# A change to a kernel

A Trainium2 kernel in raw Bass. Each change is traced through the code before it is run; then its result is given, and at the end why.

## The inputs

The reference program's inputs, by name, type and shape:

~~~text
x: float32 [16, 64, 256]
ctx_2048: float32 [16, 64, 256]
mask_BxSxS2_ff0: float32 [16, 64, 64]
g_xattn: float32 [2]
g_ffn: float32 [2]
L0_xattn_Wq: float32 [256, 256]
L0_xattn_bq: float32 [256]
L0_xattn_Wk: float32 [256, 256]
L0_xattn_bk: float32 [256]
L0_xattn_Wv: float32 [256, 256]
L0_xattn_bv: float32 [256]
L0_ffn_w_gate: float32 [1024, 256]
L0_ffn_w_up: float32 [1024, 256]
L0_ffn_w_down: float32 [256, 1024]
L0_ffn_ln_weight: float32 [1024]
L1_xattn_ln_w: float32 [256]
L1_xattn_ln_b: float32 [256]
L1_xattn_wq: float32 [2048, 256]
L1_xattn_wq_scale: float32 []
L1_xattn_q_in_scale: float32 [256]
L1_xattn_wqx: float32 [2048, 256]
L1_xattn_wqx_scale: float32 []
L1_xattn_qx_in_scale: float32 [256]
L1_xattn_wk: float32 [1024, 256]
L1_xattn_wk_scale: float32 []
L1_xattn_k_in_scale: float32 [256]
L1_xattn_wv: float32 [1024, 256]
L1_xattn_wv_scale: float32 []
L1_xattn_v_in_scale: float32 [256]
L1_xattn_w_kv_x: float32 [2048, 256]
L1_xattn_qln_w: float32 [128]
L1_xattn_qln_b: float32 [128]
L1_xattn_kln_w: float32 [128]
L1_xattn_kln_b: float32 [128]
L1_xattn_qxln_w: float32 [128]
L1_xattn_qxln_b: float32 [128]
L1_xattn_kxln_w: float32 [128]
L1_xattn_kxln_b: float32 [128]
L1_xattn_wproj: float32 [256, 4096]
L1_xattn_proj_w_scale: float32 []
L1_xattn_proj_in_scale: float32 []
L1_xattn_proj_smooth: float32 [4096]
L1_ffn_W1: float32 [7, 256, 256]
L1_ffn_Wg: float32 [7, 256, 256]
L1_ffn_W2: float32 [7, 256, 256]
L1_ffn_Ws1: float32 [256, 256]
L1_ffn_Wsg: float32 [256, 256]
L1_ffn_Ws2: float32 [256, 256]
L1_ffn_gate_w: float32 [256, 7]
L1_ffn_gate_b: float32 [7]
L1_ffn_biases: float32 [7]
~~~

## The kernel

This version passes the check below. Parts that the changes do not touch are left out, as marked.

~~~python
from contextlib import ExitStack, contextmanager
import concourse.bass as bass
from concourse import mybir
F32 = mybir.dt.float32
F32R = mybir.dt.float32r
BF16 = mybir.dt.bfloat16
U16 = mybir.dt.uint16
ALU = mybir.AluOpType
ACT = mybir.ActivationFunctionType
AX = mybir.AxisListType
P = 128
BATCH, SEQ, E = 16, 64, 256
TOK = BATCH * SEQ
TILES = TOK // P
KT = E // P
ST = 4
GROUPS = TILES // ST
INNER = 1024
HEADS, KV, D = 16, 8, 128
EXPERTS, TOP_K = 7, 3
MAGIC = 1.5 * 2.0 ** 23
FP8_MAX = 448.0
FP8_NORMAL = 2.0 ** -6
FP8_LIFT = 24.0
# ... lines 25 to 30 left out
def phase_semaphores(nc):
    taken = []
    def take(name):
        taken.append(nc.alloc_semaphore(name=name))
        return taken[-1]
# ... lines 36 to 38 left out
def flamingo_program(nc, t):
    ctx = ExitStack()
    with ctx:
        def sb(name, shape, dt=F32):
            return ctx.enter_context(nc.sbuf_tensor(name, shape, dt))
        k = {
            "x": sb("x_res", [P, TILES, E]),
            "ident": sb("ident", [P, P]),
            "identb": sb("identb", [P, P], BF16),
            "ones": sb("ones", [P, P]),
# ... lines 49 to 54 stand in the diff
            own = PassWeights(nc, left, k, slots, [("q", 0), ("q", 1), ("q", 2), ("q", 3), ("k", 0), ("k", 1), ("v", 0), ("v", 1)], range(8), False)
            ctx = PassWeights(nc, left, k, slots, [("q", 1), ("q", 2), ("q", 3), ("q", 0)], [8] * 4, True)
            own_out = OutputWeights(nc, "c", [w[:] for w in slots.p_hi], [w[:] for w in slots.p_lo], slots.p_lo_at, 0)
            freed = (2, 3, 5, 6)
            ctx_out = OutputWeights(nc, "x", *([w[i][:].rearrange("p c (h f) -> p (c h) f", f=E) for i in freed] for w in (slots.hi, slots.lo)),
                                    [slots.lo_at[i] for i in freed], HEADS * D)
            k["kvx"] = nc.dram_tensor("kvx_rows", (TILES, P, 2 * KV * D), F32, kind="Internal").ap()
# ... lines 62 to 67 stand in the diff
    CH = 512
    COUNT = 9
    def __init__(self, nc, c):
# ... lines 71 to 73 left out
        self.hi, self.hi_at = each("w_hi", self.COUNT, [P, KT, self.CH])
        self.lo, self.lo_at = each("w_lo", self.COUNT, [P, KT, self.CH])
        self.p_hi, self.p_hi_at = each("p_hi", 4, [P, 4, E])
        self.p_lo, self.p_lo_at = each("p_lo", 4, [P, 4, E])
class PassWeights:
    CH = 512
    def __init__(self, nc, c, k, slots, kinds, places, cross):
        self.nc, self.k, self.cross, self.kinds = nc, k, cross, kinds
        L = self.L = "x" if cross else "c"
        def sb(name, shape, dt=F32):
            return c.enter_context(nc.sbuf_tensor(f"{L}_{name}", shape, dt))
# ... lines 85 to 90 left out
    def semaphores(self, take):
# ... lines 92 to 95 left out
        self.hi_done, self.lo_done = take(f"{L}_hi_done"), take(f"{L}_lo_done")
# ... lines 97 to 111 left out
    def load(self, sp, t, n):
        kind, i = self.kinds[n]
        source = {"q": "L1_wqxT" if self.cross else "L1_wqT", "k": "L1_wkT", "v": "L1_wvT"}[kind]
        sp.dma_start(self.raw[n][:], t[source][:, i * self.CH:(i + 1) * self.CH].rearrange("(c p) f -> p c f", p=P)).then_inc(self.loaded[n], 16)
    def scale(self, dve):
        V = self.nc.vector
        kinds = 1 if self.cross else 3
        dve.wait_ge(self.small, 16 * (2 * kinds + 7))
        for n in range(kinds):
            V.tensor_scalar(self.sc[:, n, :], self.insc[:, n, :], self.wsc[:, n:n + 1], None, ALU.mult).then_inc(self.scales, 1)
        V.reciprocal(self.ismooth[:], self.smooth[:]).then_inc(self.scales, 1)
        V.tensor_tensor(self.coef[:, 0:1], self.pscale[:, 0:1], self.pscale[:, 1:2], ALU.mult).then_inc(self.scales, 1)
        dve.wait_ge(self.scales, kinds + 2)
        V.tensor_tensor(self.coef[:, 1:2], self.coef[:, 0:1], self.k["gate"][:, 1:2], ALU.mult).then_inc(self.scales, 1)
        self.scaled = kinds + 3
    def mean(self, dve, n):
        V, s = self.nc.vector, self.sums[:, n, :]
        dve.wait_ge(self.loaded[n], 16)
        V.tensor_reduce(s, self.raw[n][:].rearrange("p c (h d) -> p (c h) d", d=D), AX.X, ALU.add).then_inc(self.sum_done, 1)
        dve.wait_ge(self.sum_done, self.centred_count(n))
        V.tensor_scalar(s, s, 1.0 / D, None, ALU.mult).then_inc(self.mean_done, 1)
    def centre(self, pool, n):
        pool.wait_ge(self.mean_done, self.centred_count(n))
        heads = self.raw[n][:].rearrange("p c (h d) -> p (c h) d", d=D)
        self.nc.gpsimd.tensor_tensor(heads, heads, bcast(self.sums[:, n, :], 2, D), ALU.subtract).then_inc(self.centred, 1)
    def high(self, act, n):
        kind = self.kinds[n][0]
        if kind in "qk":
            act.wait_ge(self.centred, self.centred_count(n))
        else:
            act.wait_ge(self.loaded[n], 16)
        act.wait_ge(self.scales, 4 if self.cross else 6)
# ... lines 144 to 151 stand in the diff
        last.then_inc(self.lo_done, 1)
class OutputWeights:
    CH = 512
    def __init__(self, nc, L, hi, lo, lo_at, first):
        self.nc, self.L, self.hi, self.lo, self.first = nc, L, hi, lo, first
        self.raw = [nc.alloc_sbuf_tensor_at(f"{L}_praw{i}", [P, 4, E], F32, offset=lo_at[i]) for i in range(4)]
    def semaphores(self, take):
        self.loaded = [take(f"{self.L}_p_loaded{i}") for i in range(4)]
        self.hi_done, self.lo_done = take(f"{self.L}_phi_done"), take(f"{self.L}_plo_done")
    def load(self, sp, t, i):
        at = self.first + i * self.CH
        sp.dma_start(self.raw[i][:], t["L1_wprojT"][at:at + self.CH, :].rearrange("(h d) f -> d h f", d=D)).then_inc(self.loaded[i], 16)
    def high(self, act, i):
        act.wait_ge(self.loaded[i], 16)
        self.nc.scalar.activation(self.hi[i], self.raw[i][:], ACT.Copy).then_inc(self.hi_done, 1)
    def low(self, pool, i):
        pool.wait_ge(self.hi_done, i + 1)
        self.nc.gpsimd.tensor_tensor(self.lo[i], self.raw[i][:], self.hi[i].bitcast(F32), ALU.subtract).then_inc(self.lo_done, 1)
class Experts:
    NE, X, N = EXPERTS + 1, EXPERTS, ST * P
    MATS = ("L1_W1", "L1_Wg", "L1_W2")
    RING, SETS = 4, 3
    UNITS = [(0, 0), (1, 0), (2, 0), (0, 1), (1, 1), (2, 1)] + [(e, s) for e in range(3, EXPERTS + 1) for s in range(GROUPS)]
    def __init__(self, nc, c, take, k, slots, qkT_at, banks, outputs):
        self.nc, self.k = nc, k
        def sb(name, shape, dt=F32):
            return c.enter_context(nc.sbuf_tensor("m_" + name, shape, dt))
        def over(name, shape, at, dt=F32):
            return nc.alloc_sbuf_tensor_at("m_" + name, shape, dt, offset=at)
        KB, N, X, NE = 1024, self.N, self.X, self.NE
# ... lines 182 to 190 left out
        self.silu, self.h = over("silu", [P, KT, N], qkT_at), over("h", [P, KT, N], qkT_at + 4 * KB)
# ... lines 192 to 214 left out
    def load(self, sp, t, i):
        e, m = divmod(i, 3)
        if i >= self.RING:
            sp.wait_ge(self.q["w_lo_done"], i - self.RING + 1)
        flat = t[self.MATS[m]].rearrange("x k f -> (x k) f")[e * E:(e + 1) * E, :]
        sp.dma_start(self.raw[i % self.RING][:], flat.rearrange("(c p) f -> p c f", p=P)).then_inc(self.raw_loaded[i % self.RING], 16)
# ... lines 221 to 230 left out
    def high(self, act, i):
        e, m = divmod(i, 3)
        act.wait_ge(self.raw_loaded[i % self.RING], 16 * (i // self.RING + 1))
        if e >= self.SETS:
            act.wait_ge(self.q["y_done"], self.last_unit(e - self.SETS) + 1)
        self.nc.scalar.activation(self.w_hi[e % self.SETS][m][:], self.raw[i % self.RING][:], ACT.Copy).then_inc(self.q["w_hi_done"], 1)
    def low(self, pool, i):
        e, m = divmod(i, 3)
        pool.wait_ge(self.q["w_hi_done"], i + 1)
        self.nc.gpsimd.tensor_tensor(self.w_lo[e % self.SETS][m][:], self.raw[i % self.RING][:], self.w_hi[e % self.SETS][m][:].bitcast(F32),
                                     ALU.subtract).then_inc(self.q["w_lo_done"], 1)
    def moments(self, dve, j):
        V, q, u = self.nc.vector, self.q, j % 2
# ... lines 244 to 298 left out
        V, q, r = self.nc.vector, self.q, slice(s * ST, (s + 1) * ST)
# ... lines 300 to 307 left out
    def route(self, dve, s):
        V, q, X, r = self.nc.vector, self.q, self.X, slice(s * ST, (s + 1) * ST)
# ... lines 310 to 319 left out
        other, own = bcast(bp, 2, X), bcast(bp, 3, X)
# ... lines 321 to 355 left out
    def product(self, n, f, m):
        e, s = self.UNITS[n]
        w_hi, w_lo, N, dst = self.w_hi[e % self.SETS][m], self.w_lo[e % self.SETS][m], self.N, self.first[f][m]
# ... lines 359 to 365 left out
    def down(self, pe, n):
        e, s = self.UNITS[n]
        w_hi, w_lo = self.w_hi[e % self.SETS][2], self.w_lo[e % self.SETS][2]
        pe.wait_ge(self.q["hlo_done"], n * KT + KT)
        if n > 0:
            pe.wait_ge(self.q["x_done"], n * ST)
        for j in range(ST):
            out = self.out[j // 2][:, (j % 2) * E:(j % 2 + 1) * E]
            for f in range(KT):
                hi, lo = self.h_hi[n % 2][:, f, j * P:(j + 1) * P], self.h_lo[n % 2][:, f, j * P:(j + 1) * P]
                self.nc.tensor.matmul(out, hi, w_hi[:, f, :], start=f == 0, stop=False)
                self.nc.tensor.matmul(out, hi, w_lo[:, f, :], start=False, stop=False)
                last = self.nc.tensor.matmul(out, lo, w_hi[:, f, :], start=False, stop=f == KT - 1)
        last.then_inc(self.q["y_done"], 1)
# ... lines 380 to 401 left out
    def add(self, dve, n):
# ... lines 403 to 409 left out
class Norms:
    def __init__(self, nc, c, take, k):
        def sb(name, shape):
            return c.enter_context(nc.sbuf_tensor("ln_" + name, shape, F32))
# ... lines 414 to 420 left out
        V, u = self.nc.vector, n % 2
# ... lines 422 to 439 left out
class Ternary:
    def __init__(self, nc, c, take, k, values, raw, wsum):
        def sb(name, shape, dt=F32):
            return c.enter_context(nc.sbuf_tensor("tern_" + name, shape, dt))
        self.nc, self.k, self.values, self.raw, self.wsum = nc, k, values, raw, wsum
        self.colsum, self.mean, self.inverse = sb("colsum", [P, 3]), sb("mean", [P, 3]), sb("inverse", [P, 3])
# ... lines 446 to 459 left out
    def means(self, dve):
        dve.wait_ge(self.wsum_done, 1)
        self.nc.vector.tensor_scalar(self.mean[:], self.wsum[:, 0:3], 1.0 / (E * INNER), QUANT_EPS, ALU.mult, ALU.max).then_inc(self.mean_done, 1)
        dve.wait_ge(self.mean_done, 1)
        self.nc.vector.reciprocal(self.inverse[:], self.mean[:]).then_inc(self.inverse_done, 1)
    def scale(self, act, n):
# ... lines 466 to 468 left out
    def clip(self, dve, n):
        V = self.nc.vector
        dve.wait_ge(self.scaled, n + 1)
        V.tensor_scalar(self.values[n][:], self.raw[n][:], MAGIC, 1.0, ALU.subtract, ALU.min).then_inc(self.clipped, 1)
        dve.wait_ge(self.clipped, n + 1)
        V.tensor_scalar(self.values[n][:], self.values[n][:], -1.0, None, ALU.max).then_inc(self.rounded, 1)
def front(nc, t, k, weights, slots):
    with phase_semaphores(nc) as take, ExitStack() as c:
        FC = INNER // P
        N = ST * P
        W = 4 * KT
        UNITS = GROUPS * W
        def sb(name, shape, dt=F32):
            return c.enter_context(nc.sbuf_tensor("f_" + name, shape, dt))
        def over(name, shape, at, dt=F32):
            return nc.alloc_sbuf_tensor_at("f_" + name, shape, dt, offset=at)
        KB = 1024
        at = {}
# ... lines 487 to 492 left out
        lnw = over("lnw", [P, INNER], slots.lo_at[8])
        values = [placed("values", [P, KT * INNER], BF16)] + [sb(f"values{n}", [P, KT * INNER], BF16) for n in (1, 2)]
        xn = sb("xn", [P, GROUPS, ST, E])
        xq, xqT = sb("xq", [P, GROUPS, ST, E], BF16), placed("xqT", [P, GROUPS, KT, N], BF16)
        h = placed("h", [P, GROUPS, ST, INNER])
        silu = placed("silu", [P, 2, 512])
        junk = sb("junk", [P, INNER], BF16)
        hq, hT = placed("hq", [P, ST, INNER], BF16), over("hT", [P, 2, FC, P], slots.hi_at[8], BF16)
        gate_raw, bq, bk = sb("gate_raw", [P, 4]), sb("bq", [P, KT]), sb("bk", [P, KT])
# ... lines 502 to 508 stand in the diff
        v = [over("v0", [P, ST, E], slots.hi_at[8]), over("v1", [P, ST, E], at["xqT"])]
        pT = over("pT", [P, GROUPS, ST, P], at["silu"])
        wq, wk, wv = (over(n, [P, KT, E], xq_at + 2 * KB * i) for i, n in enumerate(("wq", "wk", "wv")))
        mask, s_ = over("mask", [P, TILES, SEQ], xq_at + 6 * KB), over("s", [P, GROUPS, ST, SEQ], xq_at + 8 * KB)
        bv, probs = over("bv", [P, E], xq_at + 10 * KB), over("probs", [P, GROUPS, ST, P], xq_at + 12 * KB)
        raw = [over(f"raw{n}", [P, KT * INNER], at["h"] + 8 * KB * n) for n in range(3)]
        CH, KC = 512, 2 * KV * D // 512
        ctxT = over("ctxT", [P, KT, TOK], slots.p_hi_at[0])
        kept = over("kept", [P, 4, CH], slots.p_hi_at[2])
        w_ctx = over("w_ctx", [P, KC, KT, CH], slots.p_lo_at[0])
        ctx_sums = sb("ctx_sums", [P, 2, 8])
        PRODUCTS = [(tile, chunk) for chunk in (2, 3, 0, 1) for tile in range(TILES)]
        EARLY = 16
# ... lines 522 to 528 stand in the diff
        gp, up, yp = bank[2:4], bank[4:6], bank[0:2]
        tpx, tph = bank[6][:].bitcast(BF16), [bank[6][:].bitcast(BF16), bank[7][:].bitcast(BF16)]
        tq = [bank[2:4], bank[2:4]]
        ln = Norms(nc, c, take, k)
        tern = Ternary(nc, c, take, k, values, raw, bank[7])
# ... lines 534 to 549 left out
        weights.semaphores(take)
# ... lines 551 to 627 left out
        def _(dve):
# ... lines 629 to 706 left out
            def hidden_integer(s, j):
                i = s * ST + j
                dve.wait_ge(q["hr_done"], i + 1)
                if s > 0:
                    dve.wait_ge(q["hturned"], i + 1 - ST)
                V.tensor_scalar(hq[:, j, :], h[:, s, j, :], MAGIC, None, ALU.subtract).then_inc(q["hq_done"], 1)
            def add_ffn(s):
                for j in range(ST):
                    tile, i = k["x"][:, s * ST + j, :], s * ST + j
                    dve.wait_ge(q["y_done"], i + 1)
                    V.scalar_tensor_tensor(tile, yp[i % 2][:, 0:E], od[:, s, j:j + 1], tile, ALU.mult, ALU.add).then_inc(q["ffn_done"], 1)
                dve.wait_ge(q["ffn_done"], s * ST + ST)
# ... lines 719 to 723 left out
            def round_two(u0):
                two = (u0, u0 + 1)
                for u in two:
                    dve.wait_ge(q["over_done"], u + 1)
                    V.tensor_scalar(yb[:, u % RING, :], yb[:, u % RING, :], FP8_MAX, -FP8_MAX, ALU.min, ALU.max).then_inc(q["clipped"], 1)
                for u in two:
                    dve.wait_ge(q["clipped"], u + 1)
                    V.tensor_scalar(kb[:, u % 2, :].bitcast(U16), yb[:, u % RING, :].bitcast(U16), 0x7F80, None, ALU.bitwise_and).then_inc(q["power_done"], 1)
                for u in two:
                    dve.wait_ge(q["power_done"], u + 1)
                    V.tensor_scalar(kb[:, u % 2, :], kb[:, u % 2, :], FP8_NORMAL, FP8_LIFT, ALU.max, ALU.mult).then_inc(q["lift_done"], 1)
                for u in two:
                    dve.wait_ge(q["lift_done"], u + 1)
                    V.tensor_tensor(big[:, u % 2, :], yb[:, u % RING, :], kb[:, u % 2, :], ALU.add).then_inc(q["big_done"], 1)
                for u in two:
                    s, w = u // W, u % W
                    dve.wait_ge(q["big_done"], u + 1)
                    V.tensor_tensor(k["xq"][:, w // KT, w % KT, s * N:(s + 1) * N], big[:, u % 2, :], kb[:, u % 2, :], ALU.subtract)
# ... lines 742 to 802 left out
            hidden_integer(0, 0)
            hidden(1, 5)
            hidden_integer(0, 1)
            hidden(1, 6)
            hidden_integer(0, 2)
            hidden(1, 7)
            hidden_integer(0, 3)
            hidden_largest(1, 0)
# ... lines 811 to 838 stand in the diff
            def keep_tokens(s):
                act.wait_ge(q["turned"], s + 1)
                for c_ in range(KT):
                    A.activation(anT[:, s, c_, :], tp[c_][:], ACT.Copy).then_inc(q["xnT_done"], 1)
            def keep_qk(s, n):
                dst, bias = ((qT, bq), (kT, bk))[n]
                for f in range(KT):
                    act.wait_ge(q["qk_done"], s * 4 + n * 2 + f + 1)
                    A.activation(dst[:, s, f, :], qk[f][:], ACT.Identity, bias=bias[:, f:f + 1]).then_inc(q["qk_kept"], 1)
            def exponent(s):
                act.wait_ge(q["sub_done"], s + 1)
                for b in range(2):
                    rows = slice(b * SEQ, (b + 1) * SEQ)
                    A.activation(probs[rows, s, :, b * SEQ:(b + 1) * SEQ], s_[rows, s], ACT.Exp).then_inc(q["exp_done"], 1)
            def keep_probs(s):
                act.wait_ge(q["pT_turned"], s + 1)
                A.activation(pT[:, s], tp[0][:].rearrange("p (n m) -> p n m", n=ST), ACT.Copy).then_inc(q["pT_kept"], 1)
            def keep_integers(s):
                act.wait_ge(q["xturned"], s + 1)
                A.activation(xqT[:, s].rearrange("p c m -> p (c m)"), tpx, ACT.Copy).then_inc(q["xqT_done"], 1)
            def gated(s, n):
# ... lines 860 to 865 left out
                A.activation(silu[:, i % 2, :], gp[i % 2][:], ACT.Silu, scale=dg[:, s, n // 2:n // 2 + 1]).then_inc(q["silu_done"], 1)
            def square(s, j):
# ... lines 868 to 871 left out
                A.activation(junk[:], h[:, s, j, :], ACT.Square, accum_out=ssq[:, s, j:j + 1]).then_inc(q["ssq_done"], 1)
            def round_hidden(s, j):
                act.wait_ge(q["hs_done"], s + 1)
                A.activation(h[:, s, j, :], h[:, s, j, :], ACT.Identity, scale=hs[:, s, j:j + 1], bias=k["magic"][:, 0:1]).then_inc(q["hr_done"], 1)
            def keep_hidden(s, j):
                i = s * ST + j
                act.wait_ge(q["hturned"], i + 1)
                if i >= 2:
                    act.wait_ge(q["y_done"], i - 1)
                A.activation(hT[:, i % 2].rearrange("p c m -> p (c m)"), tph[i % 2], ACT.Copy).then_inc(q["hT_done"], 1)
            def keep_context(e):
                act.wait_ge(q["ctx_done"], e + 1)
                if e >= 4:
                    act.wait_ge(stored[e % 4], 16 * (e // 4))
                A.activation(kept[:, e % 4, :], context_bank(e)[:], ACT.Copy).then_inc(q["ctx_kept"], 1)
            def weigh_tokens(s):
                act.wait_ge(q["ln_loaded"], 96)
                act.wait_ge(q["qturned"], s + 1)
                for c_ in range(KT):
                    A.activation(lnT[s][:, c_, :], tq[s][c_][:], ACT.Identity, bias=lb[:, c_:c_ + 1],
                                 scale=lw[:, c_:c_ + 1]).then_inc(q["lnT_done"], 1)
            def over_scale(u):
                s, w = u // W, u % W
                act.wait_ge(q["ins_done"], 1)
                act.wait_ge(q["lnT_done"], s * KT + w % KT + 1)
                if u >= RING:
                    act.wait_ge(q["big_done"], u - RING + 1)
                A.activation(yb[:, u % RING, :], lnT[s][:, w % KT, :], ACT.Copy, scale=inv[:, w:w + 1]).then_inc(q["over_done"], 1)
# ... lines 900 to 905 left out
            A.activation(k["gate"][:], gate_raw[:], ACT.Tanh).then_inc(q["gate_made"], 1)
# ... lines 907 to 934 left out
            for n in range(2 * ST):
                gated(1, n)
                keep_context(8 + n)
                if n == 1:
                    weights.high(act, 4)
                if n % 2 == 1 and n > 1:
                    square(1, n // 2 - 1)
# ... lines 942 to 968 stand in the diff
            T = nc.tensor
# ... lines 970 to 1004 left out
            def turn_probs(s):
                pe.wait_ge(q["exp_done"], s * 2 + 2)
                if s == 0:
                    pe.wait_ge(q["xnT_done"], GROUPS * KT)
# ... lines 1009 to 1045 left out
            def turn_hidden(s, j):
                i = s * ST + j
                pe.wait_ge(q["hq_done"], i + 1)
                if i == 0:
                    pe.wait_ge(q["xqT_done"], GROUPS)
                elif i == 1:
                    pe.wait_ge(tern.mean_done, 1)
                else:
                    pe.wait_ge(q["hT_done"], i - 1)
                for c_ in range(FC):
                    last = T.transpose(tph[i % 2][:, c_ * P:(c_ + 1) * P], hq[:, j, c_ * P:(c_ + 1) * P], k["identb"][:])
                last.then_inc(q["hturned"], 1)
            def down(s, j):
                i = s * ST + j
                pe.wait_ge(q["hT_done"], i + 1)
                if i == 0:
                    pe.wait_ge(tern.rounded, 3)
                    pe.wait_ge(q["ctx_kept"], EARLY)
                if i >= 2:
                    pe.wait_ge(q["ffn_done"], i - 1)
                for c_ in range(FC):
                    last = T.matmul(yp[i % 2][:, 0:E], hT[:, i % 2, c_, :], wd[:, c_, :], start=c_ == 0, stop=c_ == FC - 1)
                last.then_inc(q["y_done"], 1)
            def context(e):
                tile, chunk = PRODUCTS[e]
                if e == 0:
                    pe.wait_ge(q["ctx_loaded"], 16)
                    pe.wait_ge(q["pT_kept"], GROUPS)
                if e % TILES == 0:
                    pe.wait_ge(q[f"wctx_loaded{chunk}"], 16)
                    if chunk < 2:
                        pe.wait_ge(q["ccentred"], chunk + 1)
                if e == EARLY:
                    pe.wait_ge(q["h_done"], GROUPS * 2 * ST)
                elif e >= 2:
                    pe.wait_ge(q["ctx_kept"], e - 1)
                for c_ in range(KT):
                    last = T.matmul(context_bank(e)[:], ctxT[:, c_, tile * P:(tile + 1) * P], w_ctx[:, chunk, c_, :], start=c_ == 0, stop=c_ == KT - 1)
                last.then_inc(q["ctx_done"], 1)
            def turn_normed(s):
                if s > 0:
                    pe.wait_ge(q["lnT_done"], s * KT)
                for j in range(ST):
                    pe.wait_ge(ln.normed, (2 * GROUPS + s) * ST + j + 1)
# ... lines 1090 to 1109 left out
            context(0)
            for n in range(2 * ST):
# ... lines 1112 to 1114 left out
                context(1 + n)
            for n in range(2 * ST):
                gate_up(1, n)
# ... lines 1118 to 1139 stand in the diff
        def sb(name, shape, dt=F32):
            return c.enter_context(nc.sbuf_tensor(f"g_{name}", shape, dt))
        def ps(name):
            return c.enter_context(nc.psum_tensor(f"g_{name}", [P, 512], F32))
# ... lines 1144 to 1160 left out
        cat = sb("cat", [P, 2, 2 * GH, P], F32R)
        proj = [ps("proj0"), ps("proj1"), ps("proj2")]
# ... lines 1163 to 1168 stand in the diff
        UNITS = len(moe.UNITS)
        CHUNKS = (("k", 0), ("q", 0), ("q", 1), ("k", 1), ("q", 2), ("q", 3), ("v", 0), ("v", 1))
# ... lines 1171 to 1174 left out
        TURN_BANK, PROBS_BANK = (0, 0, 1, 1, 0, 1), (1, 0)
        CTX_PLACE = {0: 8, 1: 4, 2: 0, 3: 1}
# ... lines 1177 to 1186 stand in the diff
            return n >= TILES
        def weights(n):
            return ctx if cross(n) else own
        def projected(n, i):
            if not cross(n):
                return n * 8 + i + 1
            return TILES * 8 + (n - TILES) * NP + (1, 2, 4, 5).index(i) + 1
        def bank(n, i):
            return proj[CTX_BANK[i] if cross(n) else OWN_BANK[i]]
        def after_scale(eng, n, i):
# ... lines 1197 to 1202 left out
            else:
                eng.wait_ge(q["qn_done"], n * NP + (1, 2, 4, 5).index(i) + 1)
        def measured(n, i):
            return n * NN + i if not cross(n) else TILES * NN + (n - TILES) * NP + (1, 2, 4, 5).index(i)
        def measured_before(eng, n, i):
            at = measured(n, i) - 2
            if at >= TILES * NN:
                n, i = TILES + (at - TILES * NN) // NP, (1, 2, 4, 5)[at % NP]
                eng.wait_ge(q["qn_done"], n * NP + (1, 2, 4, 5).index(i) + 1)
            elif at >= 0:
# ... lines 1213 to 1215 left out
        with nc.Block() as block:
            @block.sync
            def _(sp):
                def norm_keys(n):
# ... lines 1220 to 1232 stand in the diff
                    sp.wait_ge(ctx.lo_done, n)
# ... lines 1234 to 1241 stand in the diff
                    sp.dma_start(kraw[i][:], k["kvx"][n - TILES, :, i * CH:(i + 1) * CH]).then_inc(k_loaded[i], 16)
                def back(m, after):
                    sp.wait_ge(q["qkv_done"], projected(TILES - 1, after))
                    place = CTX_PLACE[m]
                    sp.dma_start(slots.hi[place][:].bitcast(F32), k["wx"][m - 1, 0]).then_inc(q[f"back{m}"], 16)
                    sp.dma_start(slots.lo[place][:].bitcast(F32), k["wx"][m - 1, 1]).then_inc(q[f"back{m}"], 16)
                sp.wait_ge(q["hi_stored"], 16 * 3)
# ... lines 1249 to 1271 left out
                for i in range(TILES, 3 * moe.NE):
                    moe.load(sp, t, i)
                moe.store(sp, t, slice(0, ST), (UNITS - 1) * ST)
                moe.store(sp, t, slice(ST, ST + 2), UNITS * ST - 2)
                moe.store(sp, t, slice(ST + 2, TILES), UNITS * ST)
                sp.wait_ge(moe.q["stored"], 16 * 3)
            @block.gpsimd
            def _(pool):
                G = nc.gpsimd
# ... lines 1281 to 1286 stand in the diff
                def rstd(n, i):
                    at = measured(n, i)
# ... lines 1289 to 1291 left out
                def key_rstd(n):
                    heads = slice(n * KV, (n + 1) * KV)
                    pool.wait_ge(q["kve_done"], n + 1)
                    G.tensor_tensor(krs[:, heads], kve[:, heads], k["half"][:, 0:KV], ALU.pow).then_inc(q["krs_done"], 1)
                def normalise(n, h):
                    e3 = ex[:, h, :].rearrange("p (g s) -> p g s", s=SEQ)
                    pool.wait_ge(q["rec_done"], n * 2 + h + 1)
                    G.tensor_tensor(e3, e3, bcast(rc[:, h, :], 2, SEQ), ALU.mult).then_inc(q["pn_done"], 1)
                def fp8(n, h):
# ... lines 1301 to 1303 left out
                    G.tensor_tensor(cat[:, h].rearrange("p h (b s) -> p b h s", b=2), yb[:, h, :].rearrange("p (b h s) -> p b h s", b=2, s=SEQ),
                                    kb[:, h, :].rearrange("p (b h s) -> p b h s", b=2, s=SEQ), ALU.subtract).then_inc(q["cat_done"], 1)
                def ahead(n):
# ... lines 1307 to 1313 left out
                    rstd(n, 2)
                    rstd(n, 3)
# ... lines 1316 to 1322 stand in the diff
                    if not cross(m):
                        rstd(m, 0)
# ... lines 1325 to 1330 stand in the diff
                        ctx_out.low(pool, 2 * (n - TILES + 1))
                        ctx_out.low(pool, 2 * (n - TILES + 1) + 1)
                    if n in TOKENS:
                        moe.rstd(pool, TOKENS[n])
                    if not cross(m):
                        rstd(m, 3)
                    normalise(n, 1)
# ... lines 1338 to 1348 stand in the diff
                        moe.rest(pool, TOKENS[n - 1])
                    fp8(n, 0)
# ... lines 1351 to 1356 stand in the diff
                normalise(LAST, 0)
                moe.rest(pool, 4)
                moe.low(pool, 6)
# ... lines 1360 to 1362 left out
                moe.low(pool, 7)
                moe.low(pool, 8)
# ... lines 1365 to 1382 left out
            def _(dve):
                V = nc.vector
                def sums(n, i):
# ... lines 1386 to 1389 left out
                    V.tensor_reduce(ve[:, at % 2, :], sq[:, at % 2], AX.X, ALU.add).then_inc(q["ve_done"], 1)
                def key_sums(n):
                    if n == 0:
                        dve.wait_ge(q["eps_made"], 2)
                    dve.wait_ge(q["ksq_done"], n + 1)
                    V.tensor_reduce(kve[:, n * KV:(n + 1) * KV], ksq[:], AX.X, ALU.add).then_inc(q["kve_done"], 1)
                def scale(n, i):
# ... lines 1397 to 1400 left out
                    V.tensor_tensor(qn[:, i % 2, :].rearrange("p (h d) -> p h d", d=D), bank(n, i)[:].rearrange("p (h d) -> p h d", d=D),
                                    bcast(rs[:, at % 2, :], 2, D), ALU.mult).then_inc(q["qn_done"], 1)
                def less_max(n, h):
# ... lines 1404 to 1409 left out
                    V.tensor_tensor(ex[:, h, :].rearrange("p (g s) -> p g s", s=SEQ), s3, bcast(mx[:, h, :], 2, SEQ),
                                    ALU.subtract).then_inc(q["sub_done"], 1)
                def total(n, h):
                    e3 = ex[:, h, :].rearrange("p (g s) -> p g s", s=SEQ)
                    dve.wait_ge(q["exp_done"], n * 2 + h + 1)
                    V.tensor_reduce(sm[:, h, :], e3, AX.X, ALU.add).then_inc(q["sum_done"], 1)
# ... lines 1416 to 1419 left out
                def unload(n, h):
# ... lines 1421 to 1423 left out
                    V.tensor_tensor(yb[:, h, :].rearrange("p (b h s) -> p b h s", b=2, s=SEQ),
                                    op[:].rearrange("p b (h s) -> p b h s", s=SEQ),
                                    bcast(bcast(weights(n).ismooth[:, 2 * GH * h:2 * GH * (h + 1)], 1, 2), 3, SEQ), ALU.mult).then_inc(q["q1_done"], 1)
                def clip(n, h):
                    dve.wait_ge(q["q1_done"], n * 2 + h + 1)
                    V.tensor_scalar(yb[:, h, :], yb[:, h, :], FP8_MAX, -FP8_MAX, ALU.min, ALU.max).then_inc(q["clipped"], 1)
                def power(n, h):
                    dve.wait_ge(q["clipped"], n * 2 + h + 1)
                    V.tensor_scalar(kb[:, h, :].bitcast(U16), yb[:, h, :].bitcast(U16), 0x7F80, None, ALU.bitwise_and).then_inc(q["abs_done"], 1)
                    dve.wait_ge(q["abs_done"], n * 2 + h + 1)
                    V.tensor_scalar(kb[:, h, :], kb[:, h, :], FP8_NORMAL, FP8_LIFT, ALU.max, ALU.mult).then_inc(q["k_done"], 1)
# ... lines 1435 to 1440 stand in the diff
                    if n >= TILES:
                        dve.wait_ge(q["x_done"], n - TILES + 1)
                    V.scalar_tensor_tensor(tile, proj[OUT_BANK][:, 0:E], weights(n).coef[:, 1:2], tile, ALU.mult, ALU.add).then_inc(q["x_done"], 1)
                def token_moments(j):
                    dve.wait_ge(q["x_done"], TILES + j + 1)
# ... lines 1446 to 1462 stand in the diff
                    less_max(n, 0)
                    sums(m, 0)
                    sums(m, 1)
# ... lines 1466 to 1475 stand in the diff
                    if n > 0:
                        add_x(n - 1)
                    sums(m, 3)
                    scale(m, 2)
# ... lines 1480 to 1483 left out
                    scale(m, 4)
                    sums(m, 5)
                    lift(n, 0)
                    unload(n, 1)
                    clip(n, 1)
# ... lines 1489 to 1494 stand in the diff
                    if n - 1 in TOKENS:
                        moe.keep_logits(dve, TOKENS[n - 1], proj[OUT_BANK])
# ... lines 1497 to 1582 left out
            def _(act):
                A = nc.scalar
                def square(n, i):
# ... lines 1586 to 1589 left out
                    A.activation(sq[:, at % 2, :, 0:D], bank(n, i)[:].rearrange("p (h d) -> p h d", d=D), ACT.Square,
                                 scale=D ** -0.5).then_inc(q["sq_done"], 1)
                def key_squares(n):
                    act.wait_ge(q["kn_loaded"], 16 * (n + 1))
                    A.activation(ksq[:, :, 0:D], ksq[:, :, 0:D], ACT.Square, scale=D ** -0.5).then_inc(q["ksq_done"], 1)
                def scale(n, i):
                    half = CHUNKS[i][1]
                    if cross(n):
                        act.wait_ge(q["krs_done"], n - TILES + 1)
# ... lines 1599 to 1609 left out
                def keep_qk(n, i):
# ... lines 1611 to 1614 left out
                    A.activation(qkT[:, n % 2, at:at + 4, :], turns[TURN_BANK[i]][:].rearrange("p (h m) -> p h m", h=4), ACT.Identity,
                                 bias=lnp[:, w + 1:w + 2], scale=lnp[:, w:w + 1]).then_inc(q["tev_done"], 1)
                def keep_v(n, i):
                    if not cross(n):
                        act.wait_ge(q["qkv_done"], projected(n, NN + i))
                        A.activation(v[:, n % 2, i * CH:(i + 1) * CH], bank(n, NN + i)[:], ACT.Copy).then_inc(q["vev_done"], 1)
                def exponent(n, h):
                    act.wait_ge(q["sub_done"], n * 2 + h + 1)
                    A.activation(ex[:, h, :], ex[:, h, :], ACT.Exp, scale=D ** -0.5).then_inc(q["exp_done"], 1)
# ... lines 1624 to 1662 stand in the diff
                    square(m, 3)
                    keep_qk(m, 1)
                    if n == 0:
                        own_out.high(act, 2)
                    square(m, 4)
                    scale(m, 3)
# ... lines 1669 to 1676 stand in the diff
                    keep_v(m, 0)
# ... lines 1678 to 1680 left out
                def both_cross(n):
                    m = n + 1
                    if cross(n):
# ... lines 1684 to 1748 left out
            def _(pe):
                T = nc.tensor
                def project(n, i):
# ... lines 1752 to 1756 left out
                    if i == 4 and n > 1:
# ... lines 1758 to 1763 stand in the diff
                    if i == 1:
                        pe.wait_ge(q["xqc_done"], n + 1)
                        if n == TILES:
                            pe.wait_ge(ctx.lo_done, 4)
# ... lines 1768 to 1770 left out
                    elif i == 2:
# ... lines 1772 to 1854 left out
                def ahead(n):
# ... lines 1856 to 1960 left out
def kernel(**a):
# ... lines 1962 to 1970 left out
    ins = {
# ... lines 1972 to 2000 left out
~~~

## The check

Each version is built for the chip and then run in the instruction-level simulator with its race detector on. The run must end, and the outputs must be finite and agree with the reference within bounds. A version can fail by a data race, a semaphore race, a deadlock, NaN or inf, wrong values, a read of memory that it has not written, or a refusal by the build. The simulator fills memory that was never written with NaN and refuses most reads of bytes that still belong to an earlier tile. The race detector takes semaphore waits and drains, with what follows from them, as order. Queue order serves between TensorE's matmuls and transposes, except in the row-tile case below; on another engine it does not order a compute instruction's write after an earlier compute instruction's read, whatever the distance. It also counts as data races, when nothing orders them, two engines on one PSUM bank and 32-partition quadrant, reads included; two matmuls from different row tiles of one tiling mode into one bank and quadrant; and two Pool instructions in which different Q7 cores both read or both write the same 16 partitions, the cores being counted from each operand's start partition. A wait on an engine's compute instruction covers its earlier compute instructions. Most reads of SBUF or PSUM bytes last written under another tensor's name are refused, padding included.

## Change 1, to the kernel above

~~~diff
--- before.py
+++ after.py
@@ -49,6 +49,7 @@
             "half": sb("neg_half", [P, 32]),
             "gate": sb("gate", [P, 4]),
             "magic": sb("magic", [P, 1]),
+            "inv": sb("inv", [P, 4 * KT]),
         }
         with ExitStack() as right, ExitStack() as left:
             slots = Slots(nc, left)
@@ -62,6 +63,7 @@
             k["wx"] = nc.dram_tensor("wx_parts", (3, 2, P, KT, Slots.CH), F32, kind="Internal").ap()
             k["xq"] = right.enter_context(nc.sbuf_tensor("xq_all", [P, 4, KT, TOK], BF16, side="right"))
             k["xq_at"] = nc.sbuf_top
+            k["late"] = nc.alloc_sbuf_tensor_at("late_tokens", [P, KT, ST * P], F32, offset=slots.hi_at[8])
             front(nc, t, k, own, slots)
             grouped_attention(nc, t, k, slots, own, ctx, own_out, ctx_out)
 class Slots:
@@ -144,8 +146,9 @@
         for c_ in range(KT):
             last = self.nc.scalar.activation(self.hi[n][:, c_, :], self.raw[n][:, c_, :], ACT.Copy, scale=self.sc[:, "qkv".index(kind), c_:c_ + 1])
         last.then_inc(self.hi_done, 1)
-    def low(self, dve, n):
-        dve.wait_ge(self.hi_done, n + 1)
+    def low(self, dve, n, ahead=False):
+        if not ahead:
+            dve.wait_ge(self.hi_done, n + 1)
         for c_ in range(KT):
             last = self.nc.vector.scalar_tensor_tensor(self.lo[n][:, c_, :], self.raw[n][:, c_, :], self.sc[:, "qkv".index(self.kinds[n][0]), c_:c_ + 1],
                                                        self.hi[n][:, c_, :].bitcast(F32), ALU.mult, ALU.subtract)
@@ -502,7 +505,7 @@
         mx, sm, rc = sb("mx", [P, GROUPS, ST]), sb("sm", [P, GROUPS, ST]), sb("rc", [P, GROUPS, ST])
         am, sx, dg, du = (sb(n, [P, GROUPS, ST]) for n in ("am", "sx", "dg", "du"))
         ssq, ms, r, ah, hm, hinv, hs, od = (sb(n, [P, GROUPS, ST]) for n in ("ssq", "ms", "r", "ah", "hm", "hinv", "hs", "od"))
-        lw, lb, ins, inv = sb("lw", [P, KT]), sb("lb", [P, KT]), sb("ins", [P, W]), sb("inv", [P, W])
+        lw, lb, ins, inv = sb("lw", [P, KT]), sb("lb", [P, KT]), sb("ins", [P, W]), k["inv"]
         kv_at, xq_at = slots.hi_at[4], k["xq_at"]
         an, anT = over("an", [P, GROUPS, ST, E], kv_at), over("anT", [P, GROUPS, KT, N], kv_at + 8 * KB)
         qT, kT = over("qT", [P, GROUPS, KT, N], at["hq"]), over("kT", [P, GROUPS, KT, N], at["h"] + 24 * KB)
@@ -522,7 +525,7 @@
         RING = 8
         yb, kb = over("yb", [P, RING, N], at["h"], BF16), over("kb", [P, 2, N], at["h"] + 8 * KB, BF16)
         big = over("big", [P, 2, N], at["h"] + 10 * KB, BF16)
-        lnT = [over("lnT0", [P, KT, N], at["xqT"]), over("lnT1", [P, KT, N], at["silu"])]
+        lnT = [over("lnT0", [P, KT, N], at["xqT"]), k["late"]]
         qn = xn
         bank = [c.enter_context(nc.psum_tensor(f"f_bank{i}", [P, 512], F32)) for i in range(8)]
         tp, qk, vo, scores_at = bank[0:2], bank[2:4], bank[4:6], bank[6]
@@ -811,28 +814,26 @@
             hidden_largest(1, 1)
             mean_square(1)
             hidden_largest(1, 2)
-            add_ffn(0)
             hidden_largest(1, 3)
             hidden_scales(1)
+            weights.low(dve, 3)
+            add_ffn(0)
             ln.moments(dve, 4, twice=True)
             hidden_integer(1, 0)
-            hidden_integer(1, 1)
             dve.wait_ge(q["ln_loaded"], 96)
             V.reciprocal(inv[:], ins[:]).then_inc(q["ins_done"], 1)
+            hidden_integer(1, 1)
             ln.apply(dve, 4, lambda j: qn[:, 0, j, :])
             hidden_integer(1, 2)
             hidden_integer(1, 3)
-            weights.low(dve, 3)
             weights.low(dve, 4)
             round_two(0)
             add_ffn(1)
             ln.moments(dve, 5, twice=True)
             round_two(2)
             ln.apply(dve, 5, lambda j: qn[:, 1, j, :])
-            for n in range(5, 8):
-                weights.low(dve, n)
-            for u in range(4, UNITS, 2):
-                round_two(u)
+            round_two(4)
+            round_two(6)
         @block.scalar
         def _(act):
             A = nc.scalar
@@ -942,27 +943,30 @@
                 if n > 3:
                     round_hidden(0, n - 4)
             square(1, 3)
-            for j in range(ST):
-                keep_hidden(0, j)
+            keep_hidden(0, 0)
+            weights.high(act, 5)
+            keep_hidden(0, 1)
             keep_context(EARLY)
+            keep_hidden(0, 2)
             keep_context(EARLY + 1)
-            for n in range(5, 8):
-                weights.high(act, n)
+            keep_hidden(0, 3)
+            weights.high(act, 6)
             for j in range(ST):
                 round_hidden(1, j)
+                keep_context(EARLY + 2 + j)
             weigh_tokens(0)
+            weights.high(act, 7)
             for j in range(ST):
                 keep_hidden(1, j)
                 over_scale(j)
-            for u in range(4, W):
-                over_scale(u)
-                if u < 6:
-                    keep_context(EARLY - 2 + u)
+            keep_context(EARLY + 6)
+            keep_context(EARLY + 7)
+            over_scale(4)
+            over_scale(5)
             weigh_tokens(1)
-            for u in range(W, UNITS):
-                over_scale(u)
-                keep_context(EARLY - 4 + u)
-            for e in range(EARLY + 12, 32):
+            over_scale(6)
+            over_scale(7)
+            for e in range(EARLY + 8, 32):
                 keep_context(e)
         @block.tensor
         def _(pe):
@@ -1118,22 +1122,27 @@
                 if n < 7:
                     context(9 + n)
             turn_hidden(0, 0)
-            for j in range(1, ST):
-                turn_hidden(0, j)
-                down(0, j - 1)
-            down(0, ST - 1)
+            turn_hidden(0, 1)
             context(EARLY)
+            down(0, 0)
+            turn_hidden(0, 2)
             context(EARLY + 1)
+            down(0, 1)
+            turn_hidden(0, 3)
+            down(0, 2)
+            down(0, 3)
+            for e in range(EARLY + 2, EARLY + 6):
+                context(e)
+            turn_hidden(1, 0)
             turn_normed(0)
-            turn_hidden(1, 0)
             for j in range(1, ST):
                 turn_hidden(1, j)
                 down(1, j - 1)
             down(1, ST - 1)
-            context(EARLY + 2)
-            context(EARLY + 3)
+            context(EARLY + 6)
+            context(EARLY + 7)
             turn_normed(1)
-            for e in range(EARLY + 4, 32):
+            for e in range(EARLY + 8, 32):
                 context(e)
 def grouped_attention(nc, t, k, slots, own, ctx, own_out, ctx_out):
     with phase_semaphores(nc) as take, ExitStack() as c:
@@ -1163,6 +1172,8 @@
         turns = [ps("turn0"), ps("turn1")]
         sp_ = ps("scores")
         op = c.enter_context(nc.psum_tensor("g_op", [P, 2, CH], F32))
+        KEPT = 2 * KT * ST * P
+        late_y, late_k = (nc.alloc_sbuf_tensor_at(f"g_late{i}", [P, KT, ST * P], BF16, offset=slots.lo_at[8] + i * KEPT) for i in range(2))
         moe = Experts(nc, c, take, k, slots, qkT_at, [[proj[0], proj[1]], [sp_, turns[1]]], [op[:, 0], op[:, 1]])
         MATRIX = {TILES + 1 + i: i for i in range(6)}
         TOKENS = {TILES + 2 + j: j for j in range(5)}
@@ -1177,10 +1188,11 @@
         names = ("eps_made", "xqc_done", "qkv_done", "turned", "sc_done", "pt_done", "pv_done", "y_done", "sq_done", "tev_done",
                  "vev_done", "exp_done", "ptev_done", "qn_done", "kn_done", "max_done", "sub_done", "sum_done", "rec_done",
                  "pn_done", "q1_done", "clipped", "abs_done", "k_done", "big_done", "cat_done", "x_done", "ve_done", "rs_done",
-                 "k_loaded0", "k_loaded1", "kn_loaded", "ksq_done", "kve_done", "krs_done", "v_loaded0", "v_loaded1", "hi_stored", "lo_stored", "back1", "back2", "back3")
+                 "over_done", "late_clipped", "late_abs", "late_power", "late_big", "late_done", "k_loaded0", "k_loaded1", "kn_loaded", "ksq_done", "kve_done", "krs_done", "v_loaded0", "v_loaded1", "hi_stored", "lo_stored", "back1", "back2", "back3")
         q = {n: take(f"g_{n}") for n in names}
         k_loaded, v_loaded = [q["k_loaded0"], q["k_loaded1"]], [q["v_loaded0"], q["v_loaded1"]]
         ctx.semaphores(take)
+        own.lo_done = take("c_late_lows")
         own_out.semaphores(take)
         ctx_out.semaphores(take)
         def cross(n):
@@ -1220,13 +1232,16 @@
                     if n > 0:
                         sp.wait_ge(q["kve_done"], n)
                     sp.dma_start(ksq[:, :, 0:D], k["kvx"][n, :, 0:2 * CH].rearrange("p (h d) -> p h d", d=D)).then_inc(q["kn_loaded"], 16)
-                ctx.load(sp, t, 0)
                 ctx.load_small(sp, t)
                 moe.load_gates(sp, t)
                 norm_keys(0)
                 for i in range(4):
                     own_out.load(sp, t, i)
                 norm_keys(1)
+                norm_keys(2)
+                sp.wait_ge(q["late_done"], 4)
+                ctx.load(sp, t, 0)
+                norm_keys(3)
                 for n in range(1, 4):
                     sp.wait_ge(ctx.hi_done, n)
                     sp.dma_start(k["wx"][n - 1, 0], ctx.hi[n - 1][:].bitcast(F32)).then_inc(q["hi_stored"], 16)
@@ -1234,8 +1249,8 @@
                     sp.dma_start(k["wx"][n - 1, 1], ctx.lo[n - 1][:].bitcast(F32)).then_inc(q["lo_stored"], 16)
                     sp.wait_ge(q["lo_stored"], 16 * n)
                     ctx.load(sp, t, n)
-                    norm_keys(2 * n)
-                    norm_keys(2 * n + 1)
+                    norm_keys(n + 3)
+                norm_keys(7)
                 def values(n):
                     sp.dma_start(v[:, n % 2, :], k["kvx"][n - TILES, :, 2 * CH:4 * CH]).then_inc(v_loaded[n % 2], 16)
                 def keys(n, i):
@@ -1281,6 +1296,8 @@
                 def copy_tile(n):
                     if n > 1:
                         pool.wait_ge(q["qkv_done"], projected(n - 2, 5 if cross(n - 2) else 7))
+                    if n == GROUPS * 2:
+                        pool.wait_ge(q["late_done"], 3)
                     views = slice(3, 4) if cross(n) else slice(0, 3)
                     at = (n % TILES) * P
                     G.tensor_copy(xqc[:, n % 2, 0:KT * (views.stop - views.start)], k["xq"][:, views, :, at:at + P].rearrange("p v c n -> p (v c) n")).then_inc(q["xqc_done"], 1)
@@ -1316,7 +1333,6 @@
                     own_out.low(pool, 0)
                     rstd(n, 4)
                     rstd(n, 5)
-                    ctx.centre(pool, 0)
                     own_out.low(pool, 1)
                 def both(n):
                     m = n + 1
@@ -1325,6 +1341,8 @@
                     rstd(m, 1)
                     if n < LAST - 1:
                         copy_tile(n + 2)
+                    if 3 <= n < 7:
+                        ctx.centre(pool, n - 3)
                     normalise(n, 0)
                     rstd(m, 2)
                     if n in (TILES - 1, TILES):
@@ -1338,11 +1356,7 @@
                     rstd(m, 4)
                     if n in MATRIX:
                         moe.low(pool, MATRIX[n])
-                    if n in (1, 3, 5):
-                        ctx.centre(pool, (n + 1) // 2)
                     rstd(m, 5)
-                    if not cross(n):
-                        key_rstd(n)
                     if n == 0:
                         own_out.low(pool, 2)
                     if n - 1 in TOKENS:
@@ -1351,6 +1365,8 @@
                     if n == 0:
                         own_out.low(pool, 3)
                     fp8(n, 1)
+                    if not cross(n):
+                        key_rstd(n)
                 ahead(0)
                 for n in range(LAST):
                     both(n)
@@ -1435,6 +1451,19 @@
                 def lift(n, h):
                     dve.wait_ge(q["k_done"], n * 2 + h + 1)
                     V.tensor_tensor(yb[:, h, :], yb[:, h, :], kb[:, h, :], ALU.add).then_inc(q["big_done"], 1)
+                def late_tokens(view):
+                    dve.wait_ge(q["over_done"], KT * (view + 1))
+                    V.tensor_scalar(late_y[:], late_y[:], FP8_MAX, -FP8_MAX, ALU.min, ALU.max).then_inc(q["late_clipped"], 1)
+                    dve.wait_ge(q["late_clipped"], view + 1)
+                    if view > 0:
+                        dve.wait_ge(q["late_done"], view)
+                    V.tensor_scalar(late_k[:].bitcast(U16), late_y[:].bitcast(U16), 0x7F80, None, ALU.bitwise_and).then_inc(q["late_abs"], 1)
+                    dve.wait_ge(q["late_abs"], view + 1)
+                    V.tensor_scalar(late_k[:], late_k[:], FP8_NORMAL, FP8_LIFT, ALU.max, ALU.mult).then_inc(q["late_power"], 1)
+                    dve.wait_ge(q["late_power"], view + 1)
+                    V.tensor_tensor(late_y[:], late_y[:], late_k[:], ALU.add).then_inc(q["late_big"], 1)
+                    dve.wait_ge(q["late_big"], view + 1)
+                    V.tensor_tensor(k["xq"][:, view, :, ST * P:TOK], late_y[:], late_k[:], ALU.subtract).then_inc(q["late_done"], 1)
                 def add_x(n):
                     tile = k["x"][:, n % TILES, :]
                     dve.wait_ge(q["y_done"], n + 1)
@@ -1446,17 +1475,20 @@
                     moe.moments(dve, j)
                 def ahead(n):
                     dve.wait_ge(q["eps_made"], 1)
+                    own.low(dve, 5, True)
                     sums(n, 0)
                     sums(n, 1)
                     scale(n, 1)
+                    own.low(dve, 6, True)
                     sums(n, 2)
                     sums(n, 3)
                     scale(n, 2)
                     ctx.scale(dve)
+                    own.low(dve, 7, True)
                     sums(n, 4)
-                    ctx.mean(dve, 0)
                     sums(n, 5)
                     scale(n, 4)
+                    late_tokens(0)
                     scale(n, 5)
                 def both_own(n):
                     m = n + 1
@@ -1466,10 +1498,10 @@
                     total(n, 0)
                     less_max(n, 1)
                     scale(m, 1)
-                    if n % 2 == 0:
-                        ctx.low(dve, n // 2)
-                    else:
-                        ctx.mean(dve, (n + 1) // 2)
+                    if n < 3:
+                        late_tokens(n + 1)
+                    elif n > 2:
+                        ctx.low(dve, n - 3)
                     key_sums(n)
                     sums(m, 2)
                     total(n, 1)
@@ -1489,6 +1521,8 @@
                     scale(m, 5)
                     power(n, 1)
                     lift(n, 1)
+                    if 2 <= n < 6:
+                        ctx.mean(dve, n - 2)
                 def both_cross(n):
                     m = n + 1
                     less_max(n, 0)
@@ -1624,39 +1658,48 @@
                 def keep_pT(n, h):
                     act.wait_ge(q["pt_done"], n * 2 + h + 1)
                     A.activation(pT[:, h], turns[PROBS_BANK[h]][:].rearrange("p (g m) -> p g m", g=GH), ACT.Copy).then_inc(q["ptev_done"], 1)
+                def over_scale(u):
+                    if u >= KT:
+                        act.wait_ge(q["late_done"], u // KT)
+                    A.activation(late_y[:, u % KT, :], k["late"][:, u % KT, :], ACT.Copy, scale=k["inv"][:, u:u + 1]).then_inc(q["over_done"], 1)
                 def split_query(i):
                     if i > 0:
                         act.wait_ge(q["hi_stored"], 16 * i)
                     ctx.high(act, i)
                 def ahead(n):
+                    over_scale(0)
+                    over_scale(1)
                     square(n, 0)
                     square(n, 1)
                     scale(n, 0)
                     square(n, 2)
                     square(n, 3)
                     keep_qk(n, 0)
-                    own_out.high(act, 0)
                     keep_qk(n, 1)
                     square(n, 4)
                     scale(n, 3)
                     square(n, 5)
                     keep_qk(n, 2)
-                    own_out.high(act, 1)
+                    own_out.high(act, 0)
                     keep_v(n, 0)
                     keep_qk(n, 3)
                     keep_v(n, 1)
                     keep_qk(n, 4)
                     keep_qk(n, 5)
+                    own_out.high(act, 1)
                 def both_own(n):
                     m = n + 1
                     square(m, 0)
                     square(m, 1)
                     exponent(n, 0)
+                    if n > 2:
+                        split_query(n - 3)
                     key_squares(n)
                     scale(m, 0)
                     exponent(n, 1)
-                    if n == 0:
-                        split_query(0)
+                    if n < 3:
+                        over_scale(KT * (n + 1))
+                        over_scale(KT * (n + 1) + 1)
                     square(m, 2)
                     keep_qk(m, 0)
                     keep_pT(n, 0)
@@ -1669,8 +1712,6 @@
                     keep_pT(n, 1)
                     square(m, 5)
                     keep_qk(m, 2)
-                    if n in (1, 3, 5):
-                        split_query((n + 1) // 2)
                     if n == 0:
                         own_out.high(act, 3)
                     keep_qk(m, 3)
@@ -1758,6 +1799,8 @@
                         pe.wait_ge(q["x_done"], n - 1)
                     if i in BANK_BEFORE:
                         after_scale(pe, n, BANK_BEFORE[i])
+                    if n == 0 and i in (3, 6, 7):
+                        pe.wait_ge(own.lo_done, (3, 6, 7).index(i) + 1)
                     products(n, i, "qkv".index(kind), OWN_PLACE[kind, at])
                 def project_context(n, i):
                     at = CHUNKS[i][1]
~~~

### Trace

1. Hunks in order.
- `k["inv"]` [P, 8] becomes program-wide.
- `k["late"]` [P, 2, 512] F32, 4 KiB, at `slots.hi_at[8]`.
- `PassWeights.low` gains `ahead`, which skips the `hi_done` wait.
- `inv` = `k["inv"]`; `lnT[1]` = `k["late"]`.
- front DVE: `weights.low(3)` earlier; lows 5..7 and `round_two(8..14)` removed.
- front ACT: `high(5..7)`, `keep_context` reordered; `over_scale(8..15)` removed.
- front PE: `context(16..23)`, `turn_normed(0)` reordered; banks `yp`, `tq`, `tph`, `context_bank`.
- `late_y`, `late_k` BF16 at `lo_at[8]` and +2048.
- Six new semaphores; `own.lo_done` retaken.
- SP: `ctx.load(0)` behind `late_done >= 4`; `norm_keys` renumbered.
- Pool: `copy_tile` waits `late_done` at n == 4; `ctx.centre` at n = 3..6; `key_rstd` last.
- DVE: `late_tokens`; `own.low(5..7, True)`; `ctx.low`, `ctx.mean` moved.
- ACT: new `over_scale`; `split_query` at n > 2; `own_out.high` later.
- PE: `project(0, i)` waits `own.lo_done`.

2. Sizes. `KEPT` = 2·2·4·128 = 2048 bytes; `late_y` is 2·512·2 = 2048 bytes. Both fit the 4096-byte `lo[8]`. `k["late"]` fills `hi[8]` exactly. Growth is 32 bytes for `inv`, moved out of front.

3. Front ACT against PE: a cycle? `context(e)` needs `ctx_kept >= e-1`, `keep_context(e)` needs `ctx_done >= e+1`. PE: `turn_hidden(0,0)`, `(0,1)`, `context(16)`, `down(0,0)`, `turn_hidden(0,2)` (hT_done 1), `context(17)` (ctx_kept 16). ACT: `keep_hidden(0,0)`, `(0,1)`, `keep_context(16)`, `keep_hidden(0,2)` (y_done 1), `keep_context(17)`. Each need is produced earlier in the other queue. `down(0,2)` needs ffn_done 1: DVE reaches `add_ffn(0)` after `hidden_scales(1)` and `low(3)` (hi_done 4, `high(4)` already ran). `keep_hidden(0,3)` needs hturned 4 and y_done 2. `keep_context(18..21)` follow `down(0,3)` on PE. `turn_normed(1)` needs lnT_done 2. `over_scale(0..7)` never waits on `big_done` as u < RING. `keep_context(24..31)` alternates with `context(24..31)`. No cycle.

4. `hi[8]` in front: `hT` lives there, then `k["late"]` is written by `weigh_tokens(1)`. Is the write ordered after PE's last read of `hT` in `down(1,3)`? `weigh_tokens(1)` waits `qturned >= 2`, from `turn_normed(1)`, which PE issues after `down(1,3)`; a wait on it covers earlier PE instructions. ACT's own `keep_hidden(1,3)` writes are before `down(1,3)` through `hT_done`. Ordered.

5. PSUM in front. `weigh_tokens(0)` reads banks 2:4; `turn_normed(1)` waits lnT_done 2 before overwriting. `context_bank` is left out. Contexts between `down` calls cannot be confirmed; `if e == EARLY: wait h_done` indicates late contexts use the gate/up banks. If these were 2:4, `context(22)` would overlap `weigh_tokens(0)`, but the passing code had `context(18)`, `(19)` in the same place after `down(1,3)`, which waits hT_done 8, issued on ACT after `weigh_tokens(0)`; that wait covers it. Around `turn_normed(0)`: `context(20)`, `(21)` are kept just before `weigh_tokens(0)`; `turn_normed(0)` has no `ctx_kept` wait in the printed lines, so a shared bank would race; the bank is unprinted and no finding rests on it.

6. Phase boundary. `own.low(5..7, True)` reads `raw`, `hi`, `sc` written in front; `over_scale` reads `k["late"]`, `k["inv"]` under the same names. The ordering between phases lies in omitted lines (end of `phase_semaphores` and the block); `k["xq"]` and `own.hi` depend on the same boundary. CHUNKS 3, 6, 7 are k1, v0, v1, places 5, 6, 7; waits 1, 2, 3 match the three lows in order.

7. `late_tokens` chain. View 0: ACT writes `late_y[:,0]`, `[:,1]` with `inv[0..1]`, over_done 2; DVE clip, and, scale, add, subtract, each behind a wait. View 1: `over_scale(2)` waits late_done 1, after the last read of `late_y`; `late_k` rewritten behind late_done 1. View 3: u = 6, 7, over_done 8, late_done 4. Index `inv[u]`, view u//2, chunk u%2 equals the former w. Each semaphore has one incrementing engine.

8. Readers of `xq[..., 512:1024]`. `copy_tile(4)` reads views 0..2 behind late_done 3; tiles 5..7 follow on Pool after that wait. View 3 for tiles 4..7 is read at n = 12..15; Pool's `ctx.centre(0)` follows `mean_done`, from DVE after `late_tokens(3)`, and that precedes those copies.

9. Slot 8 reuse. `ctx.load(0)` waits late_done 4, then writes `ctx.raw[0]`; `ctx.high(0)` writes `hi[8]` after centred, mean, loaded. The reads of `late`, `late_y`, `late_k` are all earlier by that chain.

10. Deadlock in attention. SP order: `norm_keys(0)`, `(1)` (kve 1), `(2)` (kve 2), late_done 4, `ctx.load(0)`, `norm_keys(3)` (kve 3). `key_sums(n)` runs in DVE `both_own(n)`; `late_tokens(3)` in `both_own(2)` before `key_sums(2)`; kve 2 comes from `both_own(1)`. `ctx.mean(0)` ends `both_own(2)` and needs only the load. Pool `both(2)`: `copy_tile(4)` needs late_done 3, from DVE `both_own(1)`. ACT `both_own(0)`: `over_scale(2)` needs late_done 1, from DVE `ahead`, preceded by `scale(0,4)`, which needs no ACT work past `ahead`.

11. Weight loop. Pool `both(3)`: `centre(0)`. ACT `both_own(3)`: `split_query(0)`, then `key_squares(3)` (kn_loaded 64). DVE `both_own(3)`: `ctx.low(0)`, `key_sums(3)`, end `mean(1)` needing `ctx.load(1)`: SP n=1 stores hi, lo, loads 1, `norm_keys(4)` (kve 4). Trip n=4: centre(1), `split_query(1)` (hi_stored 16), low(1), mean(2). n=5: chunk 2, mean(3). n=6: centre(3), `split_query(3)`, `ctx.low(3)`. SP then `norm_keys(6)` after load 3, `norm_keys(7)` at kve 7.

12. Trip n = 7. The ACT condition `if n > 2: split_query(n - 3)` and DVE `elif n > 2: ctx.low(dve, n - 3)` have no upper bound, unlike `3 <= n < 7` and `2 <= n < 6`. Is `both_own(7)` called? With n = 7 it would call `ctx.high(act, 4)`, and `self.kinds[4]` is outside the four-entry list. The passing code bounds it: `if n % 2 == 0: ctx.low(n // 2) else: ctx.mean((n + 1) // 2)` at n = 7 would call `mean(4)` on `self.sums[:, 4]`, `loaded[4]`, also beyond four chunks. Since that passed, `both_own` runs for n = 0..6 only, consistent with m = n+1 being an own tile and `both_cross` testing `if cross(n)`. So the largest index is 3. `key_squares(7)`, `key_sums(7)` lie in the omitted `both_cross`.

13. `key_rstd` moved to the end of `both(n)`: waits kve n+1, read by ACT `scale` behind krs_done. Its Pool neighbour `fp8(n,1)` uses full-partition operands, as does the next `rstd`. `ctx.centre` now sits between `copy_tile` and `normalise`, all from partition 0 with 128 partitions, so each core keeps its own partitions.

14. `ctx.centre(n)` rewrites `raw` after mean; `sums` has one row per n. `hi[8]` overwrite by `high(i)` waits hi_stored 16·i; DVE `low(i-1)` read of `hi[8]` is covered through lo_done → load(i) → mean → centre. The `hi_stored` waits each have one store in flight, because store i+1 needs `high(i)`, which waits 16·i. `kn_loaded` likewise, through kve.

15. Weighing. No certain fault appears in the printed lines. The riskiest new access is `ctx.load(0)` into slot 8 over `late_y`/`late_k`, closed by `sp.wait_ge(q["late_done"], 4)`. Residual risk: the unprinted `context_bank` against `turn_normed(0)` and `yp`. The version is expected to pass.

Verdict before the run: it passes the check (chance of passing: 66 in 100).

### Result

The version passed the check.

## Why change 1 passed

A near version deadlocked:

~~~text
DeadlockException: Deadlock detected!
simulate(): machine quiescent with 15 timeline(s) still parked — deadlock:
  Core 0: ACT waits for SP, SP waits for DVE, DVE waits for ACT.
  Core 0: ACT is stuck at I-4241 (Activation, kernel.py:1628): g_kn_loaded (Sem183) is 32 and must be >= 48. SP I-1654 (DMACopy, kernel.py:1234) would add 16, but comes 1 instruction after I-1652, where SP is stuck; 5 more instructions would add to it.
  Core 0: SP is stuck at I-1652 (DMACopy, kernel.py:117): g_late_done (Sem180) is 3 and must be >= 4. DVE I-2695 (TensorTensor, kernel.py:1466) would add 1, but comes 5 instructions after I-2686, where DVE is stuck.
[cut]
~~~

From that version to this one:

~~~diff
--- before.py
+++ after.py
@@ -1239,7 +1239,7 @@
                     own_out.load(sp, t, i)
                 norm_keys(1)
+                norm_keys(2)
                 sp.wait_ge(q["late_done"], 4)
                 ctx.load(sp, t, 0)
-                norm_keys(2)
                 norm_keys(3)
                 for n in range(1, 4):
~~~

The weakest place is the order of the SP queue around the new `sp.wait_ge(q["late_done"], 4)`. Slot 8 now holds `k["late"]`, `late_y` and `late_k`, so `ctx.load(sp, t, 0)` waits for the fourth `late_tokens`. The rule comes from the code and the message: SP stands at that wait, so every load that `late_tokens(3)` needs must be issued before it.

`late_tokens(3)` runs in DVE `both_own(2)` and waits `over_done >= 8`, given by `over_scale(6)` and `over_scale(7)`. ACT issues these in `both_own(2)` after `key_squares(2)`, which waits `kn_loaded >= 16 * 3 = 48`, the third `norm_keys` load.

The near version put `norm_keys(2)` behind the wait. The message shows the cycle: ACT I-4241 has `g_kn_loaded` 32 and needs 48, SP I-1652 has `g_late_done` 3 and needs 4, and I-1654, which would add 16, sits behind it. DVE I-2686 waits for ACT, likely on `over_done`. These are plain semaphore waits, so a chip would likely hang too (not run).

Here `norm_keys(2)` precedes the wait and needs only `kve_done >= 2`, from `key_sums(1)` in `both_own(1)`. `norm_keys(3)` may stay behind, since `key_squares(3)` comes after `over_scale(7)`.

The trace in hindsight. Step 10 decided it: it set `norm_keys(2)` (kve 2, from `both_own(1)`) before `late_done` 4, but never stated the link the near version broke, `key_squares(2)` needing 48 ahead of `over_scale(6)` and `(7)`. Step 12 inferred the range n = 0..6 of `both_own` from the earlier passing indices, not from a printed loop; the build confirms it. Step 5 (`context_bank` against `turn_normed(0)`), step 6 (phase boundary), step 9 (place of `ctx.raw[0]`) and step 13 (operand partitions of `fp8`, `rstd`) rested on left-out lines; the pass settles them for the simulator only.

To carry over. When a change puts a new semaphore wait into a DMA-issuing queue, follow the awaited count back through each engine's queue, including the waits that stand ahead of its producers, and check that every load they need is issued before the new wait.
